# Moving the block-id product of the MoE routing from the Vector engine to GpSimd, with two semaphores for the hand-offs

A Trainium2 kernel in raw Bass, reviewed for correctness before it was run.

## The reference

~~~python
import numpy as np
import jax
import jax.numpy as jnp
def _softmax(x, axis=-1):
    return jax.nn.softmax(x, axis=axis)
def _gelu(x):
    return jax.nn.gelu(x, approximate=True)
def _silu(x):
    return jax.nn.silu(x)
def _sigmoid(x):
    return jax.nn.sigmoid(x)
def _layernorm(x, axis=-1, eps=1e-05):
    m = jnp.mean(x, axis=axis, keepdims=True)
    v = jnp.var(x, axis=axis, keepdims=True)
    return (x - m) / jnp.sqrt(v + eps)
def _scatter_add(tgt, idx, src, axis=0):
    return tgt.at[idx].add(src)
def _segment_sum(src, seg, n):
    return jax.ops.segment_sum(src, seg, n)
kernel_name = 'mk_vit_tower_postln_d2_tok_img768_r4_66b065'
def setup_inputs(seed: int=0):
    np.random.seed(seed)
    _w = jnp.asarray
    def _rec_inputs():
        import jax
        import jax.numpy as jnp
        _rk = jax.random.key(seed)
        x = -0.000222058 + 0.999998 * jax.random.normal(jax.random.fold_in(_rk, 1), (32, 3, 84, 84), jnp.float32)
        return x
    x = _rec_inputs()
    def _L0_tok_setup():
        import jax, jax.numpy as jnp
        import numpy as np
        from jax import lax
        HIDDEN = 192
        C_IN = 3
        PATCH = 16
        SIDE = 32
        NUM_PATCHES = SIDE * SIDE
        def _position_ids(nb_h, nb_w):
            boundaries = np.arange(1.0 / SIDE, 1.0, 1.0 / SIDE, dtype=np.float32)
            frac_h = np.arange(0.0, 1.0 - 1e-06, 1.0 / nb_h, dtype=np.float32)
            frac_w = np.arange(0.0, 1.0 - 1e-06, 1.0 / nb_w, dtype=np.float32)
            bh = np.searchsorted(boundaries, frac_h, side='right')
            bw = np.searchsorted(boundaries, frac_w, side='right')
            return jnp.asarray((bh[:, None] * SIDE + bw).reshape(-1), dtype=jnp.int32)
        key = jax.random.key(seed)
        k1, k2, k3 = jax.random.split(key, 3)
        pixel_values = jax.random.normal(k1, (32, C_IN, 128, 128), dtype=jnp.float32)
        conv_w = jax.random.normal(k2, (HIDDEN, C_IN, PATCH, PATCH), dtype=jnp.float32) * 0.02
        conv_b = jnp.zeros((HIDDEN,), dtype=jnp.float32)
        pos_table = jax.random.normal(k3, (NUM_PATCHES, HIDDEN), dtype=jnp.float32) * 0.02
        return {'pixel_values': pixel_values, 'conv_w': conv_w, 'conv_b': conv_b, 'pos_table': pos_table}
    _L0_tok_all = _L0_tok_setup()
    _L0_tok_in = {k: v for k, v in _L0_tok_all.items() if k in ('conv_w', 'conv_b', 'pos_table')}
    del _L0_tok_all
    def _L0_attn_setup():
        import jax, jax.numpy as jnp
        import numpy as np
        B, N, C = (8, 1024, 192)
        H = 8
        G = 2
        HD = C // H
        HG = H // G
        SCALE = HD ** (-0.5)
        key = jax.random.key(seed)
        k0, k1, k2, k3 = jax.random.split(key, 4)
        std = 0.02
        return {'x': jax.random.normal(k0, (B, N, C), dtype=jnp.float32), 'Wq': jax.random.normal(k1, (C, HD * G), dtype=jnp.float32) * std, 'Wkv': jax.random.normal(k2, (C, 2 * C), dtype=jnp.float32) * std, 'Wproj': jax.random.normal(k3, (C, C), dtype=jnp.float32) * std, 'bproj': jnp.zeros((C,), dtype=jnp.float32)}
    _L0_attn_all = _L0_attn_setup()
    _L0_attn_in = {k: v for k, v in _L0_attn_all.items() if k in ('Wq', 'Wkv', 'Wproj', 'bproj')}
    del _L0_attn_all
    def _L0_ffn_setup():
        import jax, jax.numpy as jnp
        import numpy as np
        TOP_K = 2
        key = jax.random.key(seed)
        ks = jax.random.split(key, 5)
        B, T, C, H, E = (4, 256, 192, 768, 8)
        x = jax.random.normal(ks[0], (B, T, C), dtype=jnp.float32)
        Wg = jax.random.normal(ks[1], (C, E), dtype=jnp.float32) * 0.02
        W1 = jax.random.normal(ks[2], (E, C, H), dtype=jnp.float32) * (1.0 / np.sqrt(C))
        b1 = jnp.zeros((E, H), dtype=jnp.float32)
        W2 = jax.random.normal(ks[3], (E, H, C), dtype=jnp.float32) * (1.0 / np.sqrt(H))
        b2 = jnp.zeros((E, C), dtype=jnp.float32)
        return {'x': x, 'Wg': Wg, 'W1': W1, 'b1': b1, 'W2': W2, 'b2': b2}
    _L0_ffn_all = _L0_ffn_setup()
    _L0_ffn_in = {k: v for k, v in _L0_ffn_all.items() if k in ('Wg', 'W1', 'b1', 'W2', 'b2')}
    del _L0_ffn_all
    def _L1_attn_setup():
        import jax, jax.numpy as jnp
        import numpy as np
        H = 12
        def _attn(q, k, v):
            D = q.shape[-1]
            scores = jnp.einsum('bhnd,bhmd->bhnm', q, k) / jnp.sqrt(jnp.asarray(D, q.dtype))
            p = jax.nn.softmax(scores, axis=-1)
            return jnp.einsum('bhnm,bhmd->bhnd', p, v)
        key = jax.random.key(seed)
        ks = jax.random.split(key, 5)
        B, N, C = (2, 512, 192)
        s = 0.02
        return {'x': jax.random.normal(ks[0], (B, N, C), jnp.float32), 'Wq': jax.random.normal(ks[1], (C, 2 * C), jnp.float32) * s, 'Wk': jax.random.normal(ks[2], (C, 2 * C), jnp.float32) * s, 'Wv': jax.random.normal(ks[3], (C, C), jnp.float32) * s, 'lambda_p': jnp.zeros((H, 1, 1), jnp.float32), 'Wo': jax.random.normal(ks[4], (C, C), jnp.float32) * s, 'bo': jnp.zeros((C,), jnp.float32)}
    _L1_attn_all = _L1_attn_setup()
    _L1_attn_in = {k: v for k, v in _L1_attn_all.items() if k in ('Wq', 'Wk', 'Wv', 'lambda_p', 'Wo', 'bo')}
    del _L1_attn_all
    def _L1_ffn_setup():
        import jax, jax.numpy as jnp
        import numpy as np
        DIM = 192
        NUM_HEADS = 12
        HEAD_DIM = DIM // NUM_HEADS
        SCALE = HEAD_DIM ** (-0.5)
        NUM_EXPERTS = 8
        RANK = 16
        ALPHA = 32
        TOPK = 2
        SCALING = ALPHA / RANK
        B, S = (8, 256)
        key = jax.random.key(seed)
        ks = jax.random.split(key, 12)
        d, e, r = (DIM, NUM_EXPERTS, RANK)
        inp = {'x': jax.random.normal(ks[0], (B, S, d), jnp.float32), 'Wg': jax.random.normal(ks[1], (e, d), jnp.float32) * 0.02, 'bg': jax.random.normal(ks[2], (e,), jnp.float32) * 0.02, 'Wqkv': jax.random.normal(ks[3], (3 * d, d), jnp.float32) * 0.02, 'bqkv': jax.random.normal(ks[4], (3 * d,), jnp.float32) * 0.02, 'Wproj': jax.random.normal(ks[5], (d, d), jnp.float32) * 0.02, 'bproj': jax.random.normal(ks[6], (d,), jnp.float32) * 0.02, 'A': jax.random.normal(ks[7], (e, r, d), jnp.float32) * 0.05, 'ba': jax.random.normal(ks[8], (e, r), jnp.float32) * 0.02, 'Bm': jax.random.normal(ks[9], (e, 3 * d, r), jnp.float32) * 0.05, 'bb': jax.random.normal(ks[10], (e, 3 * d), jnp.float32) * 0.02}
        return inp
    _L1_ffn_all = _L1_ffn_setup()
    _L1_ffn_in = {k: v for k, v in _L1_ffn_all.items() if k in ('Wg', 'bg', 'Wqkv', 'bqkv', 'Wproj', 'bproj', 'A', 'ba', 'Bm', 'bb')}
    del _L1_ffn_all
    return {'x': x, 'L0_tok_conv_w': _L0_tok_in['conv_w'], 'L0_tok_conv_b': _L0_tok_in['conv_b'], 'L0_tok_pos_table': _L0_tok_in['pos_table'], 'L0_attn_Wq': _L0_attn_in['Wq'], 'L0_attn_Wkv': _L0_attn_in['Wkv'], 'L0_attn_Wproj': _L0_attn_in['Wproj'], 'L0_attn_bproj': _L0_attn_in['bproj'], 'L0_ffn_Wg': _L0_ffn_in['Wg'], 'L0_ffn_W1': _L0_ffn_in['W1'], 'L0_ffn_b1': _L0_ffn_in['b1'], 'L0_ffn_W2': _L0_ffn_in['W2'], 'L0_ffn_b2': _L0_ffn_in['b2'], 'L1_attn_Wq': _L1_attn_in['Wq'], 'L1_attn_Wk': _L1_attn_in['Wk'], 'L1_attn_Wv': _L1_attn_in['Wv'], 'L1_attn_lambda_p': _L1_attn_in['lambda_p'], 'L1_attn_Wo': _L1_attn_in['Wo'], 'L1_attn_bo': _L1_attn_in['bo'], 'L1_ffn_Wg': _L1_ffn_in['Wg'], 'L1_ffn_bg': _L1_ffn_in['bg'], 'L1_ffn_Wqkv': _L1_ffn_in['Wqkv'], 'L1_ffn_bqkv': _L1_ffn_in['bqkv'], 'L1_ffn_Wproj': _L1_ffn_in['Wproj'], 'L1_ffn_bproj': _L1_ffn_in['bproj'], 'L1_ffn_A': _L1_ffn_in['A'], 'L1_ffn_ba': _L1_ffn_in['ba'], 'L1_ffn_Bm': _L1_ffn_in['Bm'], 'L1_ffn_bb': _L1_ffn_in['bb']}
def reference(x, L0_tok_conv_w, L0_tok_conv_b, L0_tok_pos_table, L0_attn_Wq, L0_attn_Wkv, L0_attn_Wproj, L0_attn_bproj, L0_ffn_Wg, L0_ffn_W1, L0_ffn_b1, L0_ffn_W2, L0_ffn_b2, L1_attn_Wq, L1_attn_Wk, L1_attn_Wv, L1_attn_lambda_p, L1_attn_Wo, L1_attn_bo, L1_ffn_Wg, L1_ffn_bg, L1_ffn_Wqkv, L1_ffn_bqkv, L1_ffn_Wproj, L1_ffn_bproj, L1_ffn_A, L1_ffn_ba, L1_ffn_Bm, L1_ffn_bb):
    import jax
    import jax.numpy as jnp
    def _L0_tok_ref(pixel_values, conv_w, conv_b, pos_table):
        import jax, jax.numpy as jnp
        import numpy as np
        from jax import lax
        HIDDEN = 192
        C_IN = 3
        PATCH = 16
        SIDE = 32
        NUM_PATCHES = SIDE * SIDE
        def _position_ids(nb_h, nb_w):
            boundaries = np.arange(1.0 / SIDE, 1.0, 1.0 / SIDE, dtype=np.float32)
            frac_h = np.arange(0.0, 1.0 - 1e-06, 1.0 / nb_h, dtype=np.float32)
            frac_w = np.arange(0.0, 1.0 - 1e-06, 1.0 / nb_w, dtype=np.float32)
            bh = np.searchsorted(boundaries, frac_h, side='right')
            bw = np.searchsorted(boundaries, frac_w, side='right')
            return jnp.asarray((bh[:, None] * SIDE + bw).reshape(-1), dtype=jnp.int32)
        B, _, H, W = pixel_values.shape
        nb_h, nb_w = (H // PATCH, W // PATCH)
        patches = lax.conv_general_dilated(pixel_values, conv_w, window_strides=(PATCH, PATCH), padding='VALID', dimension_numbers=('NCHW', 'OIHW', 'NCHW'))
        patches = patches + conv_b[None, :, None, None]
        embeddings = patches.reshape(B, HIDDEN, nb_h * nb_w).transpose(0, 2, 1)
        pos_ids = _position_ids(nb_h, nb_w)
        pos_emb = pos_table[pos_ids]
        return embeddings + pos_emb[None, :, :]
    def _L0_attn_ref(x, Wq, Wkv, Wproj, bproj):
        import jax, jax.numpy as jnp
        import numpy as np
        B, N, C = (8, 1024, 192)
        H = 8
        G = 2
        HD = C // H
        HG = H // G
        SCALE = HD ** (-0.5)
        b, n, c = x.shape
        q = (x @ Wq).reshape(b, 1, n, G, HD).transpose(0, 3, 1, 2, 4)
        kv = (x @ Wkv).reshape(b, n, 2, G, HG, HD).transpose(2, 0, 3, 4, 1, 5)
        k = kv[0] * SCALE
        v = kv[1]
        attn = jnp.einsum('bghnd,bghne->bghde', k.astype(jnp.float32), v.astype(jnp.float32))
        attn = jax.nn.softmax(attn, axis=-1).astype(x.dtype)
        qs = q[:, :, 0]
        out = jnp.einsum('bghde,bgne->bghnd', attn, qs)
        out = out.transpose(0, 2, 1, 3, 4).reshape(b, n, c)
        return out @ Wproj + bproj
    def _L0_ffn_ref(x, Wg, W1, b1, W2, b2):
        import jax, jax.numpy as jnp
        import numpy as np
        TOP_K = 2
        E = Wg.shape[-1]
        logits = jnp.einsum('btc,ce->bte', x, Wg)
        probs = jax.nn.softmax(logits, axis=-1)
        top_vals, top_idx = jax.lax.top_k(probs, TOP_K)
        gates = (jax.nn.one_hot(top_idx, E, dtype=probs.dtype) * top_vals[..., None]).sum(-2)
        h = jax.nn.relu(jnp.einsum('btc,ech->bteh', x, W1) + b1)
        y = jnp.einsum('bteh,ehc->btec', h, W2) + b2
        out = jnp.einsum('bte,btec->btc', gates, y)
        return out
    def _L1_attn_ref(x, Wq, Wk, Wv, lambda_p, Wo, bo):
        import jax, jax.numpy as jnp
        import numpy as np
        H = 12
        def _attn(q, k, v):
            D = q.shape[-1]
            scores = jnp.einsum('bhnd,bhmd->bhnm', q, k) / jnp.sqrt(jnp.asarray(D, q.dtype))
            p = jax.nn.softmax(scores, axis=-1)
            return jnp.einsum('bhnm,bhmd->bhnd', p, v)
        B, N, C = x.shape
        D = C // H
        q = (x @ Wq).reshape(B, N, 2, H, D).transpose(2, 0, 3, 1, 4)
        k = (x @ Wk).reshape(B, N, 2, H, D).transpose(2, 0, 3, 1, 4)
        v = (x @ Wv).reshape(B, N, H, D).transpose(0, 2, 1, 3)
        out1 = _attn(q[0], k[0], v)
        out2 = _attn(q[1], k[1], v)
        lam = jnp.exp(lambda_p)
        out = out1 - lam * out2
        out = out.transpose(0, 2, 1, 3).reshape(B, N, C)
        return out @ Wo + bo
    def _L1_ffn_ref(x, Wg, bg, Wqkv, bqkv, Wproj, bproj, A, ba, Bm, bb):
        import jax, jax.numpy as jnp
        import numpy as np
        DIM = 192
        NUM_HEADS = 12
        HEAD_DIM = DIM // NUM_HEADS
        SCALE = HEAD_DIM ** (-0.5)
        NUM_EXPERTS = 8
        RANK = 16
        ALPHA = 32
        TOPK = 2
        SCALING = ALPHA / RANK
        B, S = (8, 256)
        b, s, d = x.shape
        t = b * s
        xf = x.reshape(t, d)
        probs = jax.nn.softmax(xf @ Wg.T + bg, axis=-1)
        top_w, top_idx = jax.lax.top_k(probs, TOPK)
        combine = jnp.zeros((t, NUM_EXPERTS), x.dtype).at[jnp.arange(t)[:, None], top_idx].add(top_w)
        h = jnp.einsum('td,erd->ter', xf, A) + ba
        hw = h * combine[:, :, None]
        delta = jnp.einsum('ter,eor->to', hw, Bm) + combine @ bb
        delta = delta * SCALING
        qkv = xf @ Wqkv.T + bqkv + delta
        qkv = qkv.reshape(b, s, 3, NUM_HEADS, HEAD_DIM)
        qkv = jnp.transpose(qkv, (2, 0, 3, 1, 4))
        q, k, v = (qkv[0], qkv[1], qkv[2])
        attn = jax.nn.softmax(jnp.einsum('bhsd,bhtd->bhst', q, k) * SCALE, axis=-1)
        out = jnp.einsum('bhst,bhtd->bhsd', attn, v)
        out = jnp.transpose(out, (0, 2, 1, 3)).reshape(b, s, d)
        return out @ Wproj.T + bproj
    h = _L0_tok_ref(x, L0_tok_conv_w, L0_tok_conv_b, L0_tok_pos_table)
    h = _layernorm(h + _L0_attn_ref(h, L0_attn_Wq, L0_attn_Wkv, L0_attn_Wproj, L0_attn_bproj), axis=-1)
    h = _layernorm(h + _L0_ffn_ref(h, L0_ffn_Wg, L0_ffn_W1, L0_ffn_b1, L0_ffn_W2, L0_ffn_b2), axis=-1)
    h = _layernorm(h + _L1_attn_ref(h, L1_attn_Wq, L1_attn_Wk, L1_attn_Wv, L1_attn_lambda_p, L1_attn_Wo, L1_attn_bo), axis=-1)
    h = _layernorm(h + _L1_ffn_ref(h, L1_ffn_Wg, L1_ffn_bg, L1_ffn_Wqkv, L1_ffn_bqkv, L1_ffn_Wproj, L1_ffn_bproj, L1_ffn_A, L1_ffn_ba, L1_ffn_Bm, L1_ffn_bb), axis=-1)
    return h
_drawn_inputs = setup_inputs
def setup_inputs(seed=0):
    import zlib
    import numpy as np
    out = dict(_drawn_inputs(seed))
    spreads = {'L0_tok_conv_b': (0.0, 0.1),
     'L0_attn_bproj': (0.0, 0.1),
     'L0_ffn_b1': (0.0, 0.473),
     'L0_ffn_b2': (0.0, 0.332),
     'L1_attn_lambda_p': (0.0, 0.8),
     'L1_attn_bo': (0.0, 0.1)}
    factors = {'L0_attn_Wq': 2.749,
     'L0_attn_Wkv': 8.0,
     'L0_attn_Wproj': 2.845,
     'L1_attn_Wq': 8.0,
     'L1_attn_Wk': 8.0,
     'L1_attn_Wv': 8.0,
     'L1_attn_Wo': 8.0,
     'L1_ffn_Wg': 8.0,
     'L1_ffn_bg': 8.0,
     'L1_ffn_bqkv': 8.0,
     'L1_ffn_bproj': 10.82,
     'L1_ffn_A': 8.0,
     'L1_ffn_ba': 8.0,
     'L1_ffn_Bm': 8.0,
     'L1_ffn_bb': 8.0}
    for name, (base, spread) in spreads.items():
        noise = np.random.default_rng([zlib.crc32(name.encode()), seed]).standard_normal(out[name].shape)
        drawn = base * np.exp(spread * noise) if base else spread * noise
        out[name] = jnp.asarray(drawn.astype(out[name].dtype))
    for name, factor in factors.items():
        out[name] = (out[name] * factor).astype(out[name].dtype)
    return out
~~~

## The kernel before

This version passed the check below.

Parts that the change does not touch are left out, as marked.

~~~python
from contextlib import ExitStack
import concourse.bass as bass
from concourse import mybir
F32 = mybir.dt.float32
F32R = mybir.dt.float32r
BF16 = mybir.dt.bfloat16
I32 = mybir.dt.int32
ALU = mybir.AluOpType
ACT = mybir.ActivationFunctionType
AX = mybir.AxisListType
B, CIN, IMG, PATCH = 32, 3, 84, 16
SIDE = 32
NB = IMG // PATCH
N = NB * NB
T = B * N
C = 192
CA, CB = 128, C - 128
KP = CIN * PATCH * PATCH
KCH = KP // 128
TT = (T + 127) // 128
TP = TT * 128
PAIRS = (TT + 1) // 2
IG = 4
G = B // IG
GT = IG * N
HALF = T // 2
EPS = 1e-5
E, HID = 8, 768
HC = HID // 128
TOPK = 2
PICKS = TOPK * TT
NBLK = (TOPK * T - E) // 128 + E
NDYN = NBLK - E
THR = (T - 1) // 128
WBUF, XBUF, YBUF = 4, 4, 3
TAILR = 80
WCOLS = HID + HC * C
H0, D0 = 8, 24
HG0 = H0 // 2
CH = HG0 * D0
KV = 2 * C
WC = 256
H1, D1 = 12, 16
HQ = 4
R = 16
ADAPT = 2.0
CONSTS = [("ident", 128), ("mask1", HQ), ("iota8", E)]
MOEC = [("tri", 128), ("every", 128), ("iota128", 128), ("ids", 3 * PICKS), ("thr", THR), ("before", (E + 1) * E), ("over", E),
        ("iota_blk", NBLK), ("spare_row", NBLK)]
EXACT = 3 * 128 + 3 * PICKS
W0A = [("wkv0", KV), ("wq0", 128), ("wp0", 2 * C), ("wg0", E)]
# ... lines 52 to 55 left out
def rows(t):
    return min(128, T - 128 * t)
def view(ap, dims):
    return bass.AP(tensor=ap.tensor, offset=ap.offset, ap=[list(ap.ap[0])] + [list(d) for d in dims])
def build(nc, io):
    with ExitStack() as ctx:
        def sb(name, shape, dt=F32, scope=ctx):
            return scope.enter_context(nc.sbuf_tensor(name, shape, dt))
        def sem(name):
            return ctx.enter_context(nc.semaphore(name))
        ps = ctx.enter_context(nc.psum_tensor("ps", [128, 8, 512], F32))
# ... lines 67 to 80 left out
        moec_h = sb("moec_h", [128, EXACT], BF16)
        tri, every, iota128, ids = (col(moec_h, MOEC[:4], n) for n in ("tri", "every", "iota128", "ids"))
        thresholds, before, over_base = (col(moec, MOEC, n) for n in ("thr", "before", "over"))
        iota_blk, spare_row = (col(moec, MOEC, n) for n in ("iota_blk", "spare_row"))
        wkv0a, wkv0b = col(w0a, W0A, "wkv0"), col(w0b, W0B, "wkv0", 0, CB)
        wq0a, wq0b = col(w0a, W0A, "wq0"), col(w0b, W0B, "wq0", 0, CB + 1)
# ... lines 87 to 164 left out
        picked = sb("picked", [128, TOPK, TT, E], scope=ffn)
        pick_at = sb("pick_at", [128, 2, PICKS], scope=ffn)
        pick_mask = sb("pick_mask", [128, TT, E], BF16, scope=ffn)
        slots = sb("slots", [128, 2, PICKS], I32, scope=ffn)
        slot_row = sb("slot_row", [128, PICKS], BF16, scope=ffn)
        in_row = sb("in_row", [128, PICKS, 128], BF16, scope=ffn)
        in_blk = sb("in_blk", [128, PICKS, NBLK], BF16, scope=ffn)
        blk_ids = sb("blk_ids", [128, PICKS, NBLK, 3], BF16, scope=ffn)
        found = sb("found", [128, NBLK, 3], scope=ffn)
        from_at = sb("from_at", [128, NBLK], scope=ffn)
        blk_cmp = sb("blk_cmp", [128, NDYN, E], scope=ffn)
        blk_sum = sb("blk_sum", [128, NDYN], scope=ffn)
        blk_expert = sb("blk_expert", [128, NDYN], I32, scope=ffn)
        unused = sb("unused", [128, NBLK], scope=ffn)
        from_row = sb("from_row", [128, NBLK], I32, scope=ffn)
        to_row = sb("to_row", [128, NBLK], I32, scope=ffn)
        xs = sb("xs", [128, XBUF, C], scope=ffn)
        xga = sb("xga", [CA, 2, 128], scope=ffn)
# ... lines 183 to 203 left out
        gathered = [sem(f"gathered{b}") for b in range(XBUF)]
        scattered = [sem(f"scattered{b}") for b in range(YBUF)]
        y2_in = [sem(f"y2_in{p}") for p in range(PAIRS)]
        out_sent = sem("out_sent")
        pool_set = sem("pool_set")
        vbd_zero = sem("vbd_zero")
        warm_set, pos_in = sem("warm_set"), sem("pos_in")
        pos_ready = sem("pos_ready")
        pat_high, pat_low = sem("pat_high"), sem("pat_low")
        chunk_done, conv_done = sem("chunk_done"), sem("conv_done")
        tail_copied, tail_summed = sem("tail_copied"), sem("tail_summed")
        x0_done = sem("x0_done")
        x0_high, x0_low, x0_tails = sem("x0_high"), sem("x0_low"), sem("x0_tails")
        wkv_high, wkv_low = sem("wkv_high"), sem("wkv_low")
        xT_ready = sem("xT_ready")
        xa_done, xb_done = sem("xa_done"), sem("xb_done")
        kv_ready = sem("kv_ready")
        kv_act, kv_dve = sem("kv_act"), sem("kv_dve")
        q0_ready = sem("q0_ready")
        q0_act, q0_dve = sem("q0_act"), sem("q0_dve")
        s0_ready, s0_act, s0_dve = sem("s0_ready"), sem("s0_act"), sem("s0_dve")
        s0_shifted, s0_exp = sem("s0_shifted"), sem("s0_exp")
        inv_ready, a0_ready, a0_last = sem("inv_ready"), sem("a0_ready"), sem("a0_last")
        a0T_ready, a0T_done = sem("a0T_ready"), sem("a0T_done")
        o0_ready, o0_act, o0_dve = sem("o0_ready"), sem("o0_act"), sem("o0_dve")
        proj_ready = sem("proj_ready")
        summed = sem("summed")
        veps_ready, rstd_ready = sem("veps_ready"), sem("rstd_ready")
        x_ready = sem("x_ready")
        dve_chain = sem("dve_chain")
        x_cast, x_split, x_twice = sem("x_cast"), sem("x_split"), sem("x_twice")
        logits_ready, logits_read = sem("logits_ready"), sem("logits_read")
        shift_ready, gexp_ready, gates_ready = sem("shift_ready"), sem("gexp_ready"), sem("gates_ready")
        gT_ready, gT_done = sem("gT_ready"), sem("gT_done")
        gT_dve = sem("gT_dve")
        picks_ready, ranks_ready = sem("picks_ready"), sem("ranks_ready")
        onehot_ready, ids_ready = sem("onehot_ready"), sem("ids_ready")
        from_ready, to_ready, expert_ready = sem("from_ready"), sem("to_ready"), sem("expert_ready")
        moec_cast, x_turned, xab_done = sem("moec_cast"), sem("x_turned"), sem("xab_done")
        xs_turned, xg_done = sem("xs_turned"), sem("xg_done")
        z_ready, hid_done = sem("z_ready"), sem("hid_done")
        y_ready, ys_done, b2_done = sem("y_ready"), sem("ys_done"), sem("b2_done")
        y2_half = sem("y2_half")
        wqk_cast, wqk_split = sem("wqk_cast"), sem("wqk_split")
        lam_ready = sem("lam_ready")
        ch_act, ch_dve = sem("ch_act"), sem("ch_dve")
        v_ready, v_flat, v_placed = sem("v_ready"), sem("v_flat"), sem("v_placed")
        e_scaled = sem("e_scaled")
        qk_ready, qk_act, qk_dve = sem("qk_ready"), sem("qk_act"), sem("qk_dve")
        s1_ready, s1_shifted, s1_exp = sem("s1_ready"), sem("s1_shifted"), sem("s1_exp")
        p1_ready, p1T_ready, p1T_done = sem("p1_ready"), sem("p1T_ready"), sem("p1T_done")
        o1_ready, o1_done = sem("o1_ready"), sem("o1_done")
        hw_ready, hwT_ready, hw_done = sem("hw_ready"), sem("hwT_ready"), sem("hw_done")
        def wait(eng, s, value):
            if not isinstance(value, int) or value > 0:
                eng.wait_ge(s, value)
        X_BANK = [6, 7, 0, 1]
        TURN = {2: 0, 3: 1}
        def tok_bank(first, t):
            return ps[0:rows(t), first + t // 2, (t % 2) * C:(t % 2) * C + C]
        def spread(dst, src, j):
            whole = 512 // N
            cut = 512 - whole * N
            if j == 0:
                return [(view(dst[:, 0:1], [[32, whole], [1, N]]), view(src[:, 0:1], [[N, whole], [1, N]])),
                        (dst[:, 32 * whole:32 * whole + cut], src[:, whole * N:512])]
            rest = N - cut
            return [(dst[:, 32 * whole + cut:32 * whole + N], src[:, 0:rest]),
                    (view(dst[:, 32 * (whole + 1):32 * (whole + 1) + 1], [[32, B - whole - 1], [1, N]]),
                     view(src[:, rest:rest + 1], [[N, B - whole - 1], [1, N]]))]
        def dense(x):
            return x.rearrange("p (b n) -> p b n", n=N)
        def unpadded(x):
            return view(x[:, 0:1], [[32, B], [1, N]])
        QK_ORDER = [("k", 0), ("q", 0), ("k", 1), ("q", 1), ("k", 2), ("q", 2)]
        QK_BANKS = [[0, 1, 4, 6, 0, 1], [6, 7, 6, 7, 6, 7]]
        FF_ORDER = [("k", 0), ("kq", 1), ("q", 0)]
        FF_BANKS = [[1, 2, 3], [6, 7, 6]]
        V_BANKS = [[[2, 3], [4, 5]], [[4, 5], [7, 6]]]
        HA_BANK = [4, 4, 4, 5, 5, 5, 0, 0]
        HALF_IMG = B // 2
# ... lines 285 to 292 left out
        XT_BANK, Y_BANK = [4, 5], [6, 7]
# ... lines 294 to 296 left out
        Y_ENDS = {y_uses(j): (ys_done, j + 1) for j in range(NBLK)} | {y_uses(j) + 1: (b2_done, p + 1) for j, p in B2_AFTER.items()}
# ... lines 298 to 325 left out
        def weighted0(r, gg):
            inv = st0[:, 2 + r % 2, :].rearrange("p (g a i) -> p g i a", i=IG, g=2)[:, gg]
            return (a0[:, r % 2, gg, :, :, 0:D0], e0[:, r % 2].rearrange("p (g a i) e -> p g i a e", i=IG, g=2)[:, gg],
                    bass.AP(tensor=inv.tensor, offset=inv.offset, ap=[list(d) for d in inv.ap] + [[0, D0]]))
        block = ctx.enter_context(nc.Block())
        @block.sync
        def _(sp):
# ... lines 333 to 360 left out
            sp.wait_ge(expert_ready, 1)
            for j in range(E, NBLK):
                e = sp.value_load(blk_expert[0:1, j - E:j - E + 1], min_val=0, max_val=E - 1)
                load_block(j, e)
            for b in range(YBUF):
                sp.wait_ge(scattered[b], 16 * len(range(b, NBLK, YBUF)))
            for p in range(PAIRS):
                t0, t1 = 2 * p, min(2 * p + 2, TT)
# ... lines 369 to 377 left out
        def _(pool):
            count = {}
            def fill(ap, value, s):
                pool.memset(ap, value).then_inc(s, 1)
                count[s] = count.get(s, 0) + 1
                pool.wait_ge(s, count[s])
# ... lines 384 to 412 left out
            for r in range(3):
                pool.wait_ge(inv_ready, r + 1)
                wait(pool, a0T_ready, r - 1)
                for gg in range(2):
                    out, part, inv = weighted0(r, gg)
                    ins = pool.tensor_tensor(out, part, inv, ALU.mult)
                ins.then_inc(a0_ready, 1)
                pool.wait_ge(a0_ready, r + 1)
            def rsqrt(layer):
                for pair in range(PAIRS):
                    ts = slice(2 * pair, min(2 * pair + 2, TT))
                    pool.wait_ge(veps_ready, PAIRS * layer + pair + 1)
                    pool.tensor_tensor(rstd[:, ts], veps[:, ts], neg_half[:, ts], ALU.pow).then_inc(rstd_ready, 1)
                    pool.wait_ge(rstd_ready, PAIRS * layer + pair + 1)
            rsqrt(0)
            fill(xgb[CB:CB + 1, :, :], 1.0, vbd_zero)
            pool.wait_ge(proj_ready, TT)
            fill(v_bd[:, :, :, :], 0.0, vbd_zero)
            fill(p1[:, :, :, :, N:32], 0.0, vbd_zero)
            fill(ob[CB:CB + 1, :], 1.0, vbd_zero)
            fill(hwT[:, :], 0.0, vbd_zero)
            fill(lam[:, :, :, :], 1.0, vbd_zero)
            fill(xpa[:, :], 0.0, vbd_zero)
            fill(xpb[0:CB, :], 0.0, vbd_zero)
            def split_wqk():
                pool.wait_ge(wqk_cast, 2)
                pool.tensor_tensor(wqk_lo[:, :], wqk1a, wqk_hi[:, :].bitcast(F32), ALU.subtract).then_inc(wqk_split, 1)
                pool.wait_ge(wqk_split, 1)
                pool.tensor_tensor(wqk_tail[CB:128, :], wqk1b, wqk_tail[0:CB, :].bitcast(F32), ALU.subtract).then_inc(wqk_split, 1)
                pool.wait_ge(wqk_split, 2)
            def gather(j):
                b = j % XBUF
                if j >= XBUF:
                    pool.wait_ge(xs_turned, j - XBUF + 1)
                pool.indirect_dma_start(xs[:, b, :], None, io["x_rows"], bass.IndirectOffsetOnAxis(from_row[:, j:j + 1], 0)).then_inc(gathered[b], 16)
            def scatter(j):
                b = j % YBUF
                pool.wait_ge(ys_done, j + 1)
                pool.indirect_dma_start(io["y_rows"], bass.IndirectOffsetOnAxis(to_row[:, j:j + 1], 0), ys[:, b, :], None).then_inc(scattered[b], 16)
            pool.wait_ge(rows_out, 16 * PAIRS)
            pool.wait_ge(from_ready, 1)
            for j in range(XBUF):
                gather(j)
            pool.wait_ge(to_ready, 1)
            for j in range(NBLK):
                if j + XBUF < NBLK:
                    gather(j + XBUF)
                scatter(j)
                if j == 3:
                    split_wqk()
            pool.wait_ge(y_ready, y_uses(NBLK - 1) + 1)
            fill(qT[:, :, :, HALF:HALF + 8], 0.0, vbd_zero)
            fill(xt_lo[CB:128, :].bitcast(F32), 0.0, vbd_zero)
            rsqrt(1)
            def low_parts(n):
                pool.wait_ge(x_cast, 3 * n + 1)
                if n == 0:
                    pool.wait_ge(ch_act, 2)
                else:
                    pool.wait_ge(ch_dve, 2)
                pool.tensor_tensor(tokens(x_lo, n), images(xpa, n), tokens(x_hi, n).bitcast(F32), ALU.subtract).then_inc(x_split, 1)
                pool.wait_ge(x_cast, 3 * n + 2)
                pool.tensor_tensor(tokens(xt_lo[0:CB], n), images(xpb[0:CB], n), tokens(xt_hi[0:CB], n).bitcast(F32), ALU.subtract).then_inc(x_split, 1)
            def place_values(call, n, first, last):
                pool.wait_ge(v_flat, 4 * call + 2 * n + 2)
                if call:
                    pool.wait_ge(o1_ready, G)
                pool.wait_ge(x_split, 2 * n + 2)
                for k in range(first, last):
                    i, h = k // HQ, k % HQ
                    src = view(v_f[32 * i:32 * i + 32, 4 * n, 16 * h:16 * h + 1], [[C, 4], [64, 3], [1, 16]])
                    dst = view(v_bd[32 * h:32 * h + 32, 4 * n * IG + i, 0, 16 * h:16 * h + 1], [[IG * C, 4], [64, 3], [1, 16]])
                    pool.tensor_copy(dst, src).then_inc(v_placed, 1)
                    pool.wait_ge(v_placed, 32 * call + 16 * n + k + 1)
            def add_sets(g):
                pool.wait_ge(e_scaled, g + 1)
                if g >= 2:
# ... lines 490 to 512 left out
        PREP = 15
        PROJ_BANKS = [6, 7, 6, 7]
        def last_group(t):
            return (128 * t + rows(t) - 1) // GT
        @block.tensor
        def _(pe):
            def keep_busy(bank, n, width=128):
# ... lines 520 to 666 left out
                    pe.transpose(ps[:, X_BANK[p], at:at + n], x_tok[0:n, t, 0:CA], ident[0:n, 0:n])
                    mm = pe.transpose(ps[:, X_BANK[p], 256 + at:256 + at + n], x_tok[0:n, t, CB:C], ident[0:n, 0:n])
                mm.then_inc(x_turned, 1)
                if p < PAIRS - 1:
                    keep_busy(1, 2)
            def logits(p):
                pe.wait_ge(xab_done, p + 1)
                for t in range(2 * p, min(2 * p + 2, TT)):
                    cols = slice(128 * t, 128 * t + 128)
                    pe.matmul(ps[:, 2, E * t:E * t + E], xa[:, cols], wg0a, start=True, stop=False)
                    mm = pe.matmul(ps[:, 2, E * t:E * t + E], xb[:, cols], wg0b, start=False, stop=True)
                return mm
            for p in range(PAIRS):
                turn_pair(p)
                if p >= 1:
                    logits(p - 1)
            logits(PAIRS - 1).then_inc(logits_ready, 1)
            pe.wait_ge(wlate_in, 32)
            keep_busy(3, 3, 384)
            pe.wait_ge(moec_cast, 1)
            pe.wait_ge(picks_ready, 1)
            for t in range(TT - 1):
                pe.matmul(ps[:, 5, E * (t + 1):E * (TT + 1)].rearrange("p (t e) -> p t e", e=E), every, view(pick_mask[:, t, :], [[0, TT - t], [1, E]]),
                          start=(t == 0), stop=False, skip_group_check=True)
            pe.matmul(ps[:, 5, 0:E * (TT - 1)], tri, pick_mask[:, 0:TT - 1, :], start=False, stop=False, skip_group_check=True)
            n = rows(TT - 1)
            pe.matmul(ps[:, 5, E * (TT - 1):E * TT], tri[0:n, :], pick_mask[0:n, TT - 1, :], start=False, stop=False, skip_group_check=True)
            pe.matmul(ps[:, 5, E * TT:E * (TT + 1)], every[0:n, :], pick_mask[0:n, TT - 1, :], start=False, stop=True, skip_group_check=True).then_inc(ranks_ready, 1)
            pe.wait_ge(gates_ready, 1)
            for t in range(TT):
                n = rows(t)
                mm = pe.transpose(ps[0:E, t // 4, 128 * (t % 4):128 * (t % 4) + n], gates[0:n, t, :], ident[0:n, 0:n])
            mm.then_inc(gT_ready, 1)
            keep_busy(3, 5, 384)
            for i in range(PICKS):
                if i % TT == 0:
                    pe.wait_ge(onehot_ready, i // TT + 1)
                n = rows(i % TT)
                mm = pe.matmul(ps[:, 6, 0:3 * NBLK], in_row[0:n, i, :], blk_ids[0:n, i, :, :].rearrange("p b v -> p (b v)"), start=(i == 0), stop=(i == PICKS - 1))
            mm.then_inc(ids_ready, 1)
            keep_busy(3, 4, 384)
            def turn_rows(j):
                pe.wait_ge(gathered[j % XBUF], 16 * (j // XBUF + 1))
                wait(pe, xg_done, 2 * (j - 1))
                bank = XT_BANK[j % 2]
                pe.transpose(ps[:, bank, 0:128], xs[:, j % XBUF, 0:CA], ident)
                pe.transpose(ps[0:CB, bank, 128:256], xs[:, j % XBUF, CA:C], ident).then_inc(xs_turned, 1)
            def block_in(j):
                b = j % WBUF
                pe.wait_ge(xg_done, 2 * (j + 1))
                pe.wait_ge(w_in[b], 32 * (j // WBUF + 1))
                if j == 0:
                    pe.wait_ge(gT_done, 1)
                wait(pe, hid_done, j - 1)
                for k in range(HC):
                    out = ps[:, z_bank(j) + k // 4, 128 * (k % 4):128 * (k % 4) + 128]
                    pe.matmul(out, w1t[:, b, 128 * k:128 * k + 128], xga[:, j % 2, :], start=True, stop=False)
                    mm = pe.matmul(out, w1u[0:CB + 1, b, 128 * k:128 * k + 128], xgb[:, j % 2, :], start=False, stop=True)
                mm.then_inc(z_ready, 1)
            def block_out(j):
                b, use = j % WBUF, y_uses(j)
                pe.wait_ge(hid_done, j + 1)
                if j == 0:
                    pe.wait_ge(from_ready, 1)
                if use >= 2:
                    pe.wait_ge(*Y_ENDS[use - 2])
                for k in range(HC):
                    mm = pe.matmul(ps[:, Y_BANK[use % 2], 0:C], hid[:, j % 2, 128 * k:128 * k + 128], w1t[:, b, HID + C * k:HID + C * k + C],
                                   start=(k == 0), stop=(k == HC - 1))
                mm.then_inc(y_ready, 1)
            def bias_out(p, use):
                pe.wait_ge(*Y_ENDS[use - 2])
                for t in range(2 * p, min(2 * p + 2, TT)):
                    mm = pe.matmul(ps[0:rows(t), Y_BANK[use % 2], C * (t % 2):C * (t % 2) + C], gatesT[:, 128 * t:128 * t + rows(t)], b2r,
                                   start=(t % 2 == 0), stop=True, skip_group_check=True)
# ... lines 742 to 744 left out
            block_in(0)
            for j in range(NBLK):
                if j + 2 < NBLK:
                    turn_rows(j + 2)
                if j + 1 < NBLK:
                    block_in(j + 1)
                block_out(j)
# ... lines 752 to 754 left out
            def values(call, n, terms, k):
# ... lines 756 to 759 left out
                return mm
            def scores(call, g, slots):
                if g >= 2:
                    pe.wait_ge(s1_shifted, G * call + g - 1)
                for bank, slot, row, stack in slots:
                    for i in range(IG):
                        tok = GT * g + N * i
# ... lines 767 to 793 left out
            def project(call, t, wa, wb):
# ... lines 795 to 800 left out
                pe.matmul(out, ob[:, cols], wb, start=False, stop=True).then_inc(proj_ready, 1)
            def late_steps(call, slots, wa, wb):
                for step in range(4, G + 3):
                    if step < G + 2:
                        keep_busy(2 * (step % 2), 1, 384)
                    if step < G:
                        if step == 4:
                            pe.wait_ge(qk_act, [10, 14][call])
                        scores(call, step, slots)
                    if step <= G + 1:
                        turn(call, step - 2)
# ... lines 812 to 944 left out
        def _(act):
# ... lines 946 to 1040 left out
            copy(gatesT[:, 512:T], ps[0:E, 1, 0:T - 512]).then_inc(gT_done, 1)
            for j in range(NBLK):
                act.wait_ge(z_ready, j + 1)
                if j >= 2:
# ... lines 1045 to 1169 left out
        def _(dve):
            links = [0]
            def link(ins):
                links[0] += 1
                ins.then_inc(dve_chain, 1)
                dve.wait_ge(dve_chain, links[0])
            def over(ap, n):
                return bass.AP(tensor=ap.tensor, offset=ap.offset, ap=[list(d) for d in ap.ap] + [[0, n]])
            dve.memset(warm[:, :], 0.0).then_inc(warm_set, 1)
            for k in range(KCH):
# ... lines 1180 to 1220 left out
            def shift0(r):
                dve.wait_ge(s0_ready, 2 * r + 2)
                link(dve.tensor_reduce(st0[:, 0, :], round_of(r), AX.X, ALU.max))
                if r >= 2:
                    dve.wait_ge(s0_exp, r - 1)
                dve.tensor_tensor(s0[:, r % 2], round_of(r), over(st0[:, 0, :], D0), ALU.subtract).then_inc(s0_shifted, 1)
            def norm0(r):
                dve.wait_ge(s0_exp, r + 1)
# ... lines 1229 to 1235 left out
                for gg in range(2):
                    out, part, inv = weighted0(r, gg)
                    ins = dve.tensor_tensor(out, part, inv, ALU.mult)
                ins.then_inc(a0_last, 1)
            def kv_out(g):
# ... lines 1241 to 1276 left out
            def stats_of(layer, pair, first, res):
                t0, t1 = 2 * pair, min(2 * pair + 2, TT)
                n = rows(t0)
                if layer == 1:
                    dve.wait_ge(y2_in[pair], 16 * TOPK)
                    for t in range(t0, t1):
                        ins = dve.scalar_tensor_tensor(h_tok[0:n, t, :], y2[0:n, t, 0, :], pick_at[0:n, 1, t:t + 1], res[0:n, t, :], ALU.mult, ALU.add)
                    ins.then_inc(y2_half, 1)
                    dve.wait_ge(y2_half, pair + 1)
                    for t in range(t0, t1):
                        ins = dve.scalar_tensor_tensor(h_tok[0:n, t, :], y2[0:n, t, 1, :], pick_at[0:n, 1, TT + t:TT + t + 1], h_tok[0:n, t, :], ALU.mult, ALU.add)
                    ins.then_inc(summed, 1)
                elif layer == 0:
# ... lines 1290 to 1303 left out
            def normalized(layer, pair):
                dve.wait_ge(rstd_ready, PAIRS * layer + pair + 1)
                for t in range(2 * pair, min(2 * pair + 2, TT)):
                    n = rows(t)
                    h = tok_bank(2, t) if layer == 0 else h_tok[0:n, t, :]
                    dve.tensor_scalar(x_tok[0:n, t, :], h, mv[0:n, t, 0:1], rstd[0:n, t:t + 1],
                                      ALU.subtract, ALU.mult).then_inc(x_ready, 1)
            def layernorm(layer, banks, res):
                for pair in range(PAIRS):
# ... lines 1313 to 1317 left out
            def gating(n, factor, src):
                tiles = TT if n == 0 else G
                W = lambda k: gate_w[:, k, 0:tiles, :]
                S = lambda k: gate_s[:, k, 0:tiles]
# ... lines 1322 to 1330 left out
                link(dve.tensor_reduce(S(0), W(0), AX.X, ALU.max))
                dve.tensor_tensor(W(1), W(0), over(S(0), E), ALU.subtract).then_inc(shift_ready, 1)
                for pick in range(2):
                    src, top, hot = W(0) if pick == 0 else W(5), S(pick), W(3 + pick)
                    if pick:
                        link(dve.scalar_tensor_tensor(W(5), W(3), -3.0e38, W(0), ALU.mult, ALU.add))
                        link(dve.tensor_reduce(S(1), W(5), AX.X, ALU.max))
                    link(dve.tensor_tensor(W(6), src, over(top, E), ALU.is_equal))
                    link(dve.tensor_tensor(W(7), W(6), grid, ALU.mult))
                    link(dve.tensor_reduce(S(2 + pick), W(7), AX.X, ALU.min))
                    link(dve.tensor_tensor(hot, grid, over(S(2 + pick), E), ALU.is_equal))
                if n == 0:
                    dve.tensor_tensor(pick_mask[:, :, :], W(3), W(4), ALU.add).then_inc(picks_ready, 1)
                link(dve.tensor_tensor(W(6), W(3), W(4), ALU.add))
                dve.wait_ge(gexp_ready, n + 1)
                link(dve.tensor_reduce(S(4), W(2), AX.X, ALU.add))
                link(dve.reciprocal(S(5), S(4)))
                link(dve.tensor_tensor(W(7), W(2), over(S(5), E), ALU.mult))
                dve.scalar_tensor_tensor(gates[:, 0:tiles, :], W(7), factor, W(6), ALU.mult, ALU.mult).then_inc(gates_ready, 1)
            gating(0, 1.0, ps[:, 2, 0:TT * E].rearrange("p (t e) -> p t e", e=E))
            dve.wait_ge(ranks_ready, 1)
            rank = ps[:, 5, 0:TT * E].rearrange("p (t e) -> p t e", e=E)
            totals = ps[:, 5, TT * E:(TT + 1) * E]
            hot = gate_w[:, 3:5, 0:TT, :]
            link(dve.tensor_tensor(over_cmp[:, :].rearrange("p (e m) -> p e m", m=THR), over(totals, THR), view(thresholds, [[0, E], [1, THR]]), ALU.is_gt))
            link(dve.tensor_reduce(over_count[:, :], over_cmp[:, :].rearrange("p (e m) -> p e m", m=THR), AX.X, ALU.add))
            link(dve.tensor_tensor(over_part[:, :, :], view(over_count[:, :], [[0, E + 1], [1, E]]), before.rearrange("p (i n) -> p i n", i=E + 1), ALU.mult))
            link(dve.tensor_reduce(over_at[:, :], over_part[:, :, :], AX.X, ALU.add))
            link(dve.scalar_tensor_tensor(over_to[:, :], over_at[:, 0:E], 128.0, over_base, ALU.mult, ALU.add))
            link(dve.scalar_tensor_tensor(places[:, 0], rank, 128.0, view(over_to[:, :], [[0, TT], [1, E]]), ALU.is_ge, ALU.mult))
            link(dve.tensor_tensor(places[:, 1], rank, places[:, 0], ALU.add))
            link(dve.tensor_tensor(picked[:, :, :, :], hot, view(places[:, 1, 0, 0:1], [[0, TOPK], [1, TT * E]]).rearrange("p k (t e) -> p k t e", e=E), ALU.mult))
            link(dve.tensor_reduce(pick_at[:, 0, :].rearrange("p (k t) -> p k t", k=TOPK), picked[:, :, :, :], AX.X, ALU.add))
            first_e = gate_s[:, 2:4, 0:TT]
            link(dve.scalar_tensor_tensor(slots[:, 0, :].rearrange("p (k t) -> p k t", k=TOPK), first_e, 128.0,
                                          pick_at[:, 0, :].rearrange("p (k t) -> p k t", k=TOPK), ALU.mult, ALU.add))
            link(dve.tensor_scalar(slots[:, 1, :], slots[:, 0, :], 7, None, ALU.arith_shift_right))
            link(dve.scalar_tensor_tensor(slot_row[:, :], slots[:, 1, :], -128.0, slots[:, 0, :], ALU.mult, ALU.add))
            link(dve.tensor_tensor(in_blk[:, :, :], over(slots[:, 1, :], NBLK), view(iota_blk, [[0, PICKS], [1, NBLK]]), ALU.is_equal))
            dve.tensor_tensor(blk_ids[:, :, :, :], over(in_blk[:, :, :], 3), view(ids, [[3, PICKS], [0, NBLK], [1, 3]]), ALU.mult)
            for k in range(TOPK):
                part = slice(TT * k, TT * k + TT)
                dve.tensor_tensor(in_row[:, part, :], over(slot_row[:, part], 128), view(iota128, [[0, TT], [1, 128]]), ALU.is_equal).then_inc(onehot_ready, 1)
            link(dve.tensor_tensor(picked[:, :, :, :], hot, view(gates[:, 0, 0:1], [[0, TOPK], [1, TT * E]]).rearrange("p k (t e) -> p k t e", e=E), ALU.mult))
            dve.tensor_reduce(pick_at[:, 1, :].rearrange("p (k t) -> p k t", k=TOPK), picked[:, :, :, :], AX.X, ALU.add)
            dve.wait_ge(ids_ready, 1)
            link(dve.tensor_copy(found[:, :, :], ps[:, 6, 0:3 * NBLK].rearrange("p (b v) -> p b v", v=3)))
            link(dve.scalar_tensor_tensor(from_at[:, :], found[:, :, 0], -1.0, found[:, :, 1], ALU.add, ALU.add))
            dve.tensor_scalar(from_row[:, :], from_at[:, :], 0.0, None, ALU.max).then_inc(from_ready, 1)
            link(dve.scalar_tensor_tensor(unused[:, :], found[:, :, 0], 0.0, spare_row, ALU.is_equal, ALU.mult))
            link(dve.tensor_tensor(unused[:, :], unused[:, :], found[:, :, 0], ALU.add))
            dve.scalar_tensor_tensor(to_row[:, :], unused[:, :], -1.0, found[:, :, 2], ALU.add, ALU.add).then_inc(to_ready, 1)
            link(dve.tensor_tensor(blk_cmp[:, :, :], view(over_at[:, 1:E + 1], [[0, NDYN], [1, E]]), over(iota_blk[:, E:NBLK], E), ALU.is_le))
            link(dve.tensor_reduce(blk_sum[:, :], blk_cmp[:, :, :], AX.X, ALU.add))
            dve.tensor_scalar(blk_expert[:, :], blk_sum[:, :], float(E - 1), None, ALU.min).then_inc(expert_ready, 1)
            dve.wait_ge(vbd_zero, 1)
            def turned(j):
                dve.wait_ge(xs_turned, j + 1)
                wait(dve, z_ready, j - 1)
                bank = XT_BANK[j % 2]
                dve.tensor_copy(xga[:, j % 2, :], ps[:, bank, 0:128]).then_inc(xg_done, 1)
                dve.tensor_copy(xgb[0:CB, j % 2, :], ps[0:CB, bank, 128:256]).then_inc(xg_done, 1)
            turned(0)
            turned(1)
            for j in range(NBLK):
                if j + 2 < NBLK:
                    turned(j + 2)
                use = y_uses(j)
                dve.wait_ge(y_ready, use + 1)
                if j >= YBUF:
                    dve.wait_ge(scattered[j % YBUF], 16 * (j // YBUF))
                dve.tensor_copy(ys[:, j % YBUF, :], ps[:, Y_BANK[use % 2], 0:C]).then_inc(ys_done, 1)
                if j in B2_AFTER:
                    p = B2_AFTER[j]
                    t0, t1 = 2 * p, min(2 * p + 2, TT)
                    n = rows(t0)
                    dve.wait_ge(y_ready, use + 2)
# ... lines 1408 to 1410 left out
            def keys_out(bank, stack, n):
                src = ps[:, bank, 0:HALF]
                dve.tensor_tensor(k_bd[:, stack, :, n * HALF:n * HALF + HALF], view(src, [[0, HQ], [1, HALF]]),
                                  over(head_mask1[:, :], HALF), ALU.mult).then_inc(qk_dve, 1)
            dve.wait_ge(qk_ready, 1)
            keys_out(QK_BANKS[0][0], 0, 0)
# ... lines 1417 to 1427 left out
            for bank, slot, h in ((0, 1, 0), (1, 1, 4), (1, 2, 8)):
                link(dve.tensor_scalar(lam[:, bank, slot, :], lam_exp[:, h:h + HQ], -1.0, None, ALU.mult))
            def attention(call, two_sets):
                def shift(g):
# ... lines 1432 to 1438 left out
                    for a, b, src in parts:
# ... lines 1440 to 1446 left out
                        link(dve.tensor_reduce(top2, src, AX.X, ALU.max))
                        ins = dve.tensor_tensor(s, src, over(top2, N), ALU.subtract)
                    ins.then_inc(s1_shifted, 1)
                def norm(g):
# ... lines 1451 to 1458 left out
                    if two_sets:
                        link(dve.tensor_tensor(coef, inv, lam[:, :, :, :].rearrange("p a b c -> p (a b c)"), ALU.mult))
                        dve.tensor_tensor(e, e, over(coef, N), ALU.mult).then_inc(e_scaled, 1)
                    else:
                        dve.wait_ge(p1T_ready, n - 1)
                        dve.tensor_tensor(view(p[:, 0, 0, 0:1], [[256, 2], [32, HQ], [1, N]]),
                                          e[:, 0:8].rearrange("p (a b) m -> p a b m", a=2),
                                          over(inv[:, 0:8].rearrange("p (a b) -> p a b", a=2), N), ALU.mult)
                        dve.tensor_tensor(p[:, 1, :, 0:N], e[:, 8:12], over(inv[:, 8:12], N), ALU.mult).then_inc(p1_ready, 1)
                for step in range(G + 1):
                    if step < G:
# ... lines 1470 to 1479 left out
            def adapt(n):
                dve.wait_ge(gates_ready, 2)
                for g0, k in [(0, 3), (3, 1)] if n == 0 else [(4, 2), (6, 2)]:
                    src = view(adapter_out(g0)[:, 0:1], [[128 + E, k], [R, E], [1, R]])
                    ins = dve.tensor_tensor(hw_tok[:, g0:g0 + k, :].rearrange("p g (e r) -> p g e r", r=R), src, over(gates[:, g0:g0 + k, :], R), ALU.mult)
                ins.then_inc(hw_ready, 1)
            def gates_out(n):
# ... lines 1487 to 1496 left out
def kernel(**inputs):
# ... lines 1498 to 1540 left out
    consts = {
        "ident": [(0, np.eye(128))],
        "mask1": [(0, row[:, None] % 64 // D1 == np.arange(HQ)[None, :])],
        "iota8": [(0, np.tile(np.arange(E) - E, (128, 1)))],
    }
    everywhere = lambda v: [(0, np.broadcast_to(np.asarray(v, np.float32).reshape(1, -1), (128, np.size(v))))]
    e_of, blk = np.arange(E), np.arange(NBLK)
    first_id = np.concatenate([T * k + 128 * np.arange(TT) for k in range(TOPK)])
    moec = {
        "tri": [(0, row[:, None] < row[None, :])], "every": [(0, np.ones((128, 128)))],
        "iota128": everywhere(row), "thr": everywhere(128 * np.arange(1, THR + 1)),
        "before": everywhere(e_of[None, :] < np.arange(E + 1)[:, None]),
        "over": everywhere(128 * (E - 1 - e_of)), "iota_blk": everywhere(blk - E),
        "ids": [(0, np.stack([np.broadcast_to(row[:, None] + 1, (128, PICKS)), np.broadcast_to(first_id % T, (128, PICKS)),
                              np.broadcast_to(first_id, (128, PICKS))], axis=-1).reshape(128, -1))],
        "spare_row": [(0, TOPK * T + 1 + 128 * blk[None, :] + row[:, None])],
    }
# ... lines 1558 to 1574 left out
    for name, v in arrays.items():
        feed[f"in_{name}"] = np.ascontiguousarray(v)
        io[name] = nc.dram_tensor(f"in_{name}", v.shape, F32, kind="ExternalInput").ap()
    io["x_rows"] = nc.dram_tensor("x_rows", (T, C), F32).ap()
    io["y_rows"] = nc.dram_tensor("y_rows", (TOPK * T + 128 * NBLK, C), F32).ap()
    io["out"] = nc.dram_tensor("out", (T, C), F32, kind="ExternalOutput").ap()
# ... lines 1581 to 1584 left out
~~~

## The change

The routing stage multiplies a one-hot of block membership (`in_blk`) by the constant `ids` to form the operand `blk_ids` of the matmul that inverts the token-to-slot map. This version takes that product off the Vector engine, which is on the critical path here, and runs it on the otherwise idle GpSimd while the Vector engine goes on to build `in_row`. `blk_hot` tells GpSimd that `in_blk` is complete, and `blk_ids_ready` tells the TensorEngine that `blk_ids` is complete.

~~~diff
--- before.py
+++ after.py
@@ -237,8 +237,9 @@
         gT_ready, gT_done = sem("gT_ready"), sem("gT_done")
         gT_dve = sem("gT_dve")
         picks_ready, ranks_ready = sem("picks_ready"), sem("ranks_ready")
         onehot_ready, ids_ready = sem("onehot_ready"), sem("ids_ready")
+        blk_hot, blk_ids_ready = sem("blk_hot"), sem("blk_ids_ready")
         from_ready, to_ready, expert_ready = sem("from_ready"), sem("to_ready"), sem("expert_ready")
         moec_cast, x_turned, xab_done = sem("moec_cast"), sem("x_turned"), sem("xab_done")
         xs_turned, xg_done = sem("xs_turned"), sem("xg_done")
         z_ready, hid_done = sem("z_ready"), sem("hid_done")
@@ -448,8 +449,13 @@
             def scatter(j):
                 b = j % YBUF
                 pool.wait_ge(ys_done, j + 1)
                 pool.indirect_dma_start(io["y_rows"], bass.IndirectOffsetOnAxis(to_row[:, j:j + 1], 0), ys[:, b, :], None).then_inc(scattered[b], 16)
+            pool.wait_ge(blk_hot, 1)
+            one = in_blk[:, :, :]
+            pool.tensor_tensor(blk_ids[:, :, :, :], bass.AP(tensor=one.tensor, offset=one.offset, ap=[list(d) for d in one.ap] + [[0, 3]]),
+                               view(ids, [[3, PICKS], [0, NBLK], [1, 3]]), ALU.mult).then_inc(blk_ids_ready, 1)
+            pool.wait_ge(blk_ids_ready, 1)
             pool.wait_ge(rows_out, 16 * PAIRS)
             pool.wait_ge(from_ready, 1)
             for j in range(XBUF):
                 gather(j)
@@ -700,8 +706,10 @@
             keep_busy(3, 5, 384)
             for i in range(PICKS):
                 if i % TT == 0:
                     pe.wait_ge(onehot_ready, i // TT + 1)
+                    if i == 0:
+                        pe.wait_ge(blk_ids_ready, 1)
                 n = rows(i % TT)
                 mm = pe.matmul(ps[:, 6, 0:3 * NBLK], in_row[0:n, i, :], blk_ids[0:n, i, :, :].rearrange("p b v -> p (b v)"), start=(i == 0), stop=(i == PICKS - 1))
             mm.then_inc(ids_ready, 1)
             keep_busy(3, 4, 384)
@@ -1365,10 +1373,9 @@
             link(dve.scalar_tensor_tensor(slots[:, 0, :].rearrange("p (k t) -> p k t", k=TOPK), first_e, 128.0,
                                           pick_at[:, 0, :].rearrange("p (k t) -> p k t", k=TOPK), ALU.mult, ALU.add))
             link(dve.tensor_scalar(slots[:, 1, :], slots[:, 0, :], 7, None, ALU.arith_shift_right))
             link(dve.scalar_tensor_tensor(slot_row[:, :], slots[:, 1, :], -128.0, slots[:, 0, :], ALU.mult, ALU.add))
-            link(dve.tensor_tensor(in_blk[:, :, :], over(slots[:, 1, :], NBLK), view(iota_blk, [[0, PICKS], [1, NBLK]]), ALU.is_equal))
-            dve.tensor_tensor(blk_ids[:, :, :, :], over(in_blk[:, :, :], 3), view(ids, [[3, PICKS], [0, NBLK], [1, 3]]), ALU.mult)
+            dve.tensor_tensor(in_blk[:, :, :], over(slots[:, 1, :], NBLK), view(iota_blk, [[0, PICKS], [1, NBLK]]), ALU.is_equal).then_inc(blk_hot, 1)
             for k in range(TOPK):
                 part = slice(TT * k, TT * k + TT)
                 dve.tensor_tensor(in_row[:, part, :], over(slot_row[:, part], 128), view(iota128, [[0, TT], [1, 128]]), ALU.is_equal).then_inc(onehot_ready, 1)
             link(dve.tensor_tensor(picked[:, :, :, :], hot, view(gates[:, 0, 0:1], [[0, TOPK], [1, TT * E]]).rearrange("p k (t e) -> p k t e", e=E), ALU.mult))
~~~

## The check

The check is the build for the chip, then a run in the instruction-level simulator with its race detector on. The run must end, and the outputs must be finite and agree with the reference within bounds. The ways it can end:

A. it passes
B. a data race: two accesses to the same memory (SBUF, PSUM or DRAM) that nothing orders, a PSUM bank conflict among them
C. a semaphore race: a wait that different increments can meet, or an increment or clear that is not ordered with a wait and can change what the wait sees
D. deadlock or hang: instructions wait on each other for ever, whether the build finds the cycle, the simulator stops, or the run times out
E. NaN or inf turns up in an output or on the way
F. wrong values: finite, but they differ from the reference by more than the check allows
G. a read of memory that was never written or still holds another tile's data, or an access out of bounds
H. the build refuses the kernel: no space, an operand or instruction that the hardware rules do not allow, or a check of the builder such as low-precision accumulation
I. the chip stops the program with an error

## The review, before the run

Sizes first: T = 800, TT = 7, PICKS = 14, NBLK = 1592 // 128 + 8 = 20. The moved product covers 14·20·3 = 840 bf16 elements per partition.

**`in_blk`, DVE to Pool.** The only writer is the `is_equal` that now ends in `.then_inc(blk_hot, 1)`. The only reader is Pool, after `pool.wait_ge(blk_hot, 1)`. That is one increment against one wait of 1. No later DVE instruction reads `in_blk`, so dropping its `link` loses no self-ordering. The next DVE work reads `slot_row`, which is still linked one line above.

`dve_chain` stays consistent, because `link` counts its own calls in `links[0]`. No other engine is shown waiting on it.

**`blk_ids`, Pool to PE.** Pool increments `blk_ids_ready` once. PE waits for 1 at `i == 0`, before the first of the 14 matmuls. PE is in order, so the other 13 are covered. The old cover through `onehot_ready` no longer reaches `blk_ids`, and the new wait replaces it. `onehot_ready` still has two increments against waits of 1 and 2, for `in_row`.

**`ids` on Pool.** It lives in `moec_h`, whose cast is in lines not shown, and Pool has no visible direct wait on `moec_cast`. The order is transitive. PE does `pe.wait_ge(moec_cast, 1)` before the rank matmuls, whose last one increments `ranks_ready`. DVE waits for that before the routing chain, and `blk_hot` comes after it. DVE's own reads of `iota128` and the old read of `ids` show no other wait than this path.

**Reuse of scoped memory.** Both buffers are in the `ffn` scope, so earlier and later phases may share their bytes.
- Earlier phases: everything DVE had observed before the old write is passed on by `blk_hot`, and DVE work itself completes in order.
- Later phases: `ids_ready` follows PE's wait on `blk_ids_ready`. DVE waits on `ids_ready`, ACT reaches its MoE work through `z_ready`, SP through `expert_ready`.
- Pool's own later fills of `qT` and `xt_lo` wait for the last `y_ready`, and Pool also waits for its own product.

**Deadlock.** Pool now blocks on `blk_hot` before `rows_out` and `from_ready`. To reach `blk_hot`, DVE needs `gexp_ready` from ACT and `ranks_ready` from PE. PE's rank matmuls need `wlate_in`, `moec_cast` and `picks_ready`. None of these visibly needs a Pool step after the new wait. The Pool steps before it (`rsqrt(0)` and the fills after `proj_ready`) precede MoE routing. The later `from_ready` wait already depended on the same chain, so the new edge PE ← Pool ← DVE closes no cycle. The gathers stay behind `from_ready`.

**Access patterns and engine rules.** The inline `bass.AP` repeats what `over(in_blk, 3)` did. All three operands have shape [128, 14, 20, 3], with three free dimensions. Pool already runs `weighted0` with a zero-step innermost dimension and three free dimensions. Everything is in SBUF, so the skill page "PSUM — Partial Sum Buffer", which bars GpSimd from PSUM, is respected. The dtype here is bf16, where the Pool `tensor_tensor` calls shown use 4-byte data. The skill page "GPSIMD Engine Reference" gives ordinary elementwise work as fp32 compute, and nothing there bars bf16.

**Numerics.** The factor is 0 or 1. The ids are at most 128, multiples of 128 up to 768, and `first_id` up to 1568 = 49·32, all exact in bf16. The product is identical on either engine.

**PSUM.** Bank 6 keeps its writer and its reader, still ordered by `ids_ready`. `keep_busy` around it stays on bank 3.

**Semaphores.** Two more on top of roughly 110 visible plus those left out stays under the 256 on the core, of which some are reserved.

The least trusted place is Pool's read of `ids` together with the reuse of `ffn` memory, since both rest on transitive ordering and partly on hidden lines. The bf16 operand on Pool comes next.

Chances: A 92%, B 3%, C 0.5%, D 1.5%, E 0.3%, F 0.7%, G 0.5%, H 1.3%, I 0.2%.

Forecast: A

## The result

The version passed the check. It also gave the right result on a Trainium2 chip.

## Which parts matter

Each of these was run through the same check:

- the change without its part at lines 452 to 452 (from `pool.wait_ge(rows_out, 16 * PAIRS)`) of the kernel before: deadlocked ("DeadlockException: Deadlock detected! / simulate(): machine quiescent with 51 timeline(s) still parked — deadlock: /   core 0 I-1264: parked on DeviceAcquire { device: Engine { engine: PE, component: WAIT_STAGE }, role: OTHER, parts: DeviceParts { mask: 65535, mode: 0 } }")
- the change without its part at lines 704 to 704 (from `n = rows(i % TT)`) of the kernel before: read memory that it had not written, or went out of bounds ("RuntimeError: Attempt to read data for sbuf tensor blk_ids (id: 77) accessed memory that's potentially conflicting with /   - pat (line 63, ")

## Why

The product now crosses two engine boundaries: its input was previously handed over within the Vector engine by a `link`, and its output was covered for PE by the later `onehot_ready`. Each crossing got its own semaphore. The result and the two runs with a part left out agree that the second crossing needs both its increment and its wait.

**Pool to TensorEngine on `blk_ids`.** Pool's `tensor_tensor` ends in `.then_inc(blk_ids_ready, 1)`. PE waits with `pe.wait_ge(blk_ids_ready, 1)` at `i == 0`, before the first matmul that takes `blk_ids`. The other 13 of the PICKS = 14 matmuls follow on the same in-order engine.

The older wait, `pe.wait_ge(onehot_ready, i // TT + 1)`, covers only `in_row`. In the version before, it covered `blk_ids` too, because the Vector engine issued that product ahead of the `in_row` instructions.

With the new PE wait left out, the simulator refused the read: "Attempt to read data for sbuf tensor blk_ids (id: 77) accessed memory that's potentially conflicting with". The line goes on to name `pat`. This fits bytes that an earlier tensor had used and that Pool had not yet rewritten when PE read them. So in this run `onehot_ready` did not hold PE back until Pool had written `blk_ids`.

**The wait needs its producer.** With the inserted Pool lines left out, the run deadlocked, and the parked timeline printed is one on PE. In code order, the PE wait stands before the matmul loop's `mm.then_inc(ids_ready, 1)`. The Vector engine's `dve.wait_ge(ids_ready, 1)` stands before its increment of `from_ready`. Pool's `pool.wait_ge(from_ready, 1)` stands before its gathers. With nothing to raise `blk_ids_ready`, PE stops there, and the other two wait behind it. The index I-1264 is not tied to a source line by anything shown.

**Where Pool does the work.** The product stands before `pool.wait_ge(from_ready, 1)`. Had it been placed after that line, Pool would wait for the Vector engine, which waits for PE, which waits for Pool. That would be a cycle (not run).

**Vector engine to Pool on `in_blk`.** The `is_equal` that writes `in_blk` increments `blk_hot` once, and Pool waits for 1 before reading. Dropping `link` there is sound because the only same-engine reader left with the moved instruction. The next Vector instructions read `slot_row`, which is still linked. Omitting `pool.wait_ge(blk_hot, 1)` would leave the read of `in_blk` unordered (not run on its own; the run without the Pool part removed the whole block).

**The constant `ids` and the reused bytes.** Pool has no visible direct wait on the cast. PE waits for `moec_cast` before the rank matmuls, which end in `ranks_ready`. The Vector engine waits for `ranks_ready` before it forms `in_blk`, and `blk_hot` follows. The race detector reported nothing on this read, which agrees with the chain; hidden Pool lines could add another order. The refused read points to `blk_ids` sharing bytes with `pat`. The passing run reported no unordered access there, but which waits order Pool's write after the last use of `pat` cannot be read from the printed lines.

**Values and operands.** The zero-stride operand has the same shape as `over(in_blk[:, :, :], 3)`. The factors are 0 or 1 and the ids are exact in bf16. The build took the bf16 operands on GpSimd, and the chip's result was right.

**What is not settled.** Pool's own `pool.wait_ge(blk_ids_ready, 1)` looks redundant. Pool's later `from_ready` wait already follows PE's matmuls, which follow the product. No run removes it alone. No timing is shown, so whether the move is faster is unknown.

## On a chip

A simulator pass leaves open whether the overlap pays. The skill page "SBUF — State Buffer" says a Vector instruction with two SBUF inputs contends with a GpSimd instruction that reads SBUF, which applies to the `in_row` comparisons beside the moved product. The chip run gave the right result, but no time is shown.

## The review in hindsight

The forecast was right. The deciding step was "The old cover through `onehot_ready` no longer reaches `blk_ids`, and the new wait replaces it." The run without that wait failed on exactly the `blk_ids` read. The deadlock paragraph also named the new edge PE ← Pool ← DVE, whose Pool part the other run left out; it did not spell out that `from_ready` follows PE through `ids_ready`.

One step was thinner than it reads. For the reuse of bytes from earlier phases it says "DVE work itself completes in order" and names neither the earlier tensor nor its last user. The tool message later named `pat` as the tensor involved. The conclusion held, but it rested on a general statement where the specific chain of waits could only partly be followed in the printed lines.

The review could also have said how narrow the safe position of the Pool code is. It notes that the gathers stay behind `from_ready`, but not that the product placed behind that wait would close a cycle.

## What to carry to other kernels

When an instruction moves to another engine, list every order that its old place in the program gave for free, and check for each one which semaphore or chain of waits now carries it. Here the consumer's existing wait on `onehot_ready` no longer covered the moved operand, and the run without the new wait failed on that read. A new wait also needs its producer to be reachable: check that the producer does not stand, in its own engine's order, behind a wait that depends on the consumer.
